# A change to a kernel

A Trainium2 kernel in raw Bass. Each change is traced through the code before it is run; then its result is given, and at the end why.

## The inputs

The reference program's inputs, by name, type and shape:

~~~text
L0_attn_x: float32 [2, 2048, 256]
L0_attn_norm_w: float32 [256]
L0_attn_in_proj_w: float32 [1024, 256]
L0_attn_conv_w: float32 [512, 4]
L0_attn_conv_b: float32 [512]
L0_attn_x_proj_w: float32 [48, 512]
L0_attn_dt_proj_w: float32 [512, 16]
L0_attn_dt_proj_b: float32 [512]
L0_attn_A_log: float32 [512, 16]
L0_attn_D: float32 [512]
L0_attn_out_proj_w: float32 [256, 512]
L0_ffn_w1_w: float32 [1024, 256]
L0_ffn_w1_s: float32 [1024]
L0_ffn_w2_w: float32 [1024, 256]
L0_ffn_w2_s: float32 [1024]
L0_ffn_h1_w: float32 [1024, 1024]
L0_ffn_h1_s: float32 [1024]
L0_ffn_h2_w: float32 [1024, 1024]
L0_ffn_h2_s: float32 [1024]
L0_ffn_w3_w: float32 [256, 1024]
L0_ffn_w3_s: float32 [256]
~~~

## The kernel

This version passes the check below. Parts that the changes do not touch are left out, as marked.

~~~python
from contextlib import ExitStack
import concourse.bass as bass
from concourse import mybir
ALU = mybir.AluOpType
ACT = mybir.ActivationFunctionType
AX = mybir.AxisListType
F32 = mybir.dt.float32
F32R = mybir.dt.float32r
I32 = mybir.dt.int32
P = 128
T = 256
TT = T // P
# ... lines 13 to 15 left out
class Steps:
    def __init__(self, sem, names):
        self.sem, self.names = sem, list(names)
        self.per_chunk = len(self.names)
    def at(self, chunk, name):
        return chunk * self.per_chunk + (2 * self.per_chunk + self.names.index(name) + 1)
    def piece(self, chunk, index):
        return chunk * (16 * self.per_chunk) + index * 16 + (2 * self.per_chunk + 1) * 16
def build(nc, x, in_proj, x_proj, dt_proj, out_proj, w1, w2, h1, h2, w3, cols, w3_s, out):
    B, L, DM = x.shape
    R, DI = dt_proj.shape
    N = (x_proj.shape[1] - R) // 2
    HID = w1.shape[1]
    CONV = 4
    DT, KM, HM = DI // P, DM // P, HID // P
    CHUNKS = B * L // T
    PER_SEQ = L // T
    assert B == 2 and PER_SEQ % 2 == 0 and N % 2 == 0 and (DT, KM, HM, TT) == (4, 2, 8, 2) and DM == T
    at, col_at = 0, {}
# ... lines 35 to 40 left out
    x_out = out.rearrange("b (c t p) d -> (b c) p t d", t=TT, p=P)
    ctx = ExitStack()
    with ctx:
        def sb(name, shape, dt=F32):
            return ctx.enter_context(nc.sbuf_tensor(name, shape, dt))
        def pb(name, shape):
            return ctx.enter_context(nc.psum_tensor(name, shape, F32))
        def sem(name):
            return ctx.enter_context(nc.semaphore(name))
        w_in = sb("w_in", [P, KM, 2 * DI])
        AT_DT, AT_C = 2 * 32, 3 * 32
        XC = AT_C + N
        w_x = sb("w_x", [P, DT, XC])
        w_dt = sb("w_dt", [AT_DT + R, DI])[AT_DT:AT_DT + R, :]
        w_out = sb("w_out", [P, DT, DM])
        w_1 = sb("w_1", [P, KM, HID], F32R)
        w_2 = sb("w_2", [P, KM, HID], F32R)
        w_h1 = sb("w_h1", [P, HM, HID], F32R)
        w_h2 = sb("w_h2", [P, HM, HID], F32R)
        w_3 = sb("w_3", [P, HM, DM], F32R)
        s_3 = sb("s_3", [P, DM])
        col = sb("col", [P, COLS])
        A = sb("A", [P, DT * N])
        ident = sb("ident", [P, P])
# ... lines 65 to 74 stand in the diff
        hn = e_sp[:, 0:2, :]
        hT = e_sp[:, 2:4, :]
        dtx = xdbl[AT_DT:AT_DT + R, :]
        all_stats = sb("stats", [P, 3, TT, 6])
        hstat, tstat, fstat = (all_stats[:, i, :, :] for i in range(3))
        moments = sb("moments", [P, 3, TT, 2])
        hmv, tmv, fmv = (moments[:, i, :, :] for i in range(3))
        hsm = sb("hsm", [P, 12, TT])
        LOADS, PER_LOAD = 8, N // 8
        Bs = sb("Bs", [P, 2, PER_LOAD, T])
        b_rows = nc.dram_tensor("b_rows", [2, N * T], F32, kind="Internal")
        acc = sb("acc", [P, TT, DI])
        S = [sb(f"S{i}", [P, DT, T]) for i in range(3)]
# ... lines 88 to 95 left out
        xt = sb("xt", [P, TT, DM])
        o = sb("o", [P, TT, DM])
        x1_both = sb("x1", [P, 2, TT, DM])
        x1 = [x1_both[:, i, :, :] for i in range(2)]
        xf_hi = sb("xf_hi", [P, KM, T], F32R)
        Rw = sb("Rw", [P, HM, T])
        Ghi = sb("Ghi", [P, HM, T], F32R)
        Glo = sb("Glo", [P, HM, T], F32R)
        xf_lo = sb("xf_lo", [P, KM, T], F32R)
        xfT_hi, xfT_lo = xf_hi[:, :, :], xf_lo[:, :, :]
        mr = [sb(f"mr{i}", [P, 2, TT]) for i in range(2)]
        tsm = sb("tsm", [P, 12, TT])
        fsm = sb("fsm", [P, 6, TT])
        SC = HID
        w_piece = sb("w_piece", [P, 2 * P])
# ... lines 111 to 114 left out
        LAYER_PIECES = HM * HM // 2
        TAIL_PIECES = 2 * HM + LAYER_PIECES
        END_PIECES = LAYER_PIECES + TT * HM
        dA = [pb(f"dA{i}", [P, 2, T]) for i in range(2)]
        sT = [pb(f"sT{i}", [P, DI]) for i in range(TT)]
        hP = [pb(f"hP{i}", [P, 2, T]) for i in range(2)]
        fP = [pb(f"fP{i}", [P, 2, T]) for i in range(2)]
        def c_(name, i, n=1):
            return col[:, col_at[name] + i:col_at[name] + i + n]
        B_ORDER = [(i + HM // 4) % (HM // 2) for i in range(HM // 2)]
        head_vec = Steps(sem("head_vec"),
                         ["x_stats", "x_aggr", "tap0", "tap1", "tap2",
                          "t1", "res", "log1p", "delta"])
        scan_vec = Steps(sem("scan_vec"),
                         [f"{k}{n}" for n in range(N) for k in ("d01_", "d23_")])
        acc_vec = Steps(sem("acc_vec"), [f"y{t}_{n}" for n in range(N) for t in range(TT)])
        tail_vec = Steps(sem("tail_vec"),
                         ["y_d0", "y_d1", "yz0", "yz1", "o_add", "o_stats", "o_aggr", "x_stats", "x_aggr", "xf_lo"] + [f"b{m}" for i in B_ORDER for m in (2 * i, 2 * i + 1)])
        end_vec = Steps(sem("end_vec"),
                        ["stats", "aggr"])
        head_act = Steps(sem("head_act"),
                         ["hn", "hT", "halo", "z0", "z1", "u0", "u1", "cbase", "silu0", "silu1",
                          "zs", "dtx", "ct", "v0", "v1", "e", "l", "first_decay"])
        decay_act = Steps(sem("decay_act"), [f"{k}{n}" for n in range(N) for k in ("e01_", "e23_")])
        carry_act = Steps(sem("carry_act"), [f"h{n}" for n in range(N)])
        tail_act = Steps(sem("tail_act"),
                         ["o_base", "o_norm", "xf", "xf_hi"] + [f"a{m}" for m in range(HM)]
                         + ["silu1", "silu0", "hi0_1", "hi0_0"] + [f"h1_{m}" for m in range(HM - 1)]
                         + ["gelu1_0", f"h1_{HM - 1}", "hi1_0", "gelu1_1", "hi1_1"])
        end_act = Steps(sem("end_act"), [f"h2_{m}" for m in range(HM - 1)]
                        + ["gelu2_0", f"h2_{HM - 1}", "hi2_0", "gelu2_1", "hi2_1", "w3", "norm"])
        head_pe = Steps(sem("head_pe"), ["hT", "z0", "z1", "u0", "u1", "xp", "cT", "d0", "d1"])
        turn_pe = Steps(sem("turn_pe"), [f"t{t}_{n}" for n in range(N) for t in range(TT)])
        tail_pe = Steps(sem("tail_pe"),
                        ["yT0", "yT1", "out", "xfT"] + [f"a{i}" for i in range(HM // 2)] + [f"b{i}" for i in B_ORDER]
                        + [f"h1_{m}" for m in range(HM)])
        end_pe = Steps(sem("end_pe"), [f"h2_{m}" for m in range(HM)] + ["w3"])
        head_pool = Steps(sem("head_pool"), ["first_rate", "X"])
        ROOT = ["minus", "w", "h", "g", "s", "sw", "n", "r", "nmr"]
        head_ln = Steps(sem("head_ln"), ["minus", "w1", "v", "w", "h", "g", "s", "sw", "n", "r", "nmr", "mr"])
        tail_ln = Steps(sem("tail_ln"), [f"{s}_{k}" for s in "ox" for k in ROOT])
        end_ln = Steps(sem("end_ln"), ROOT)
        carry_pool = Steps(sem("carry_pool"), ["low", "high"])
        scan_pool = Steps(sem("scan_pool"), [f"{k}{n}" for n in range(N) for k in ("product", "dBu")])
        tail_pool = Steps(sem("tail_pool"), ["x1", "lo0_1", "lo0_0"])
        end_pool = Steps(sem("end_pool"), ["lo1_0", "lo1_1", "lo2_0", "lo2_1", "out", "sum"])
        xh_in = Steps(sem("xh_in"), ["dma"] * 15 + ["landed"])
        xt_in = Steps(sem("xt_in"), ["dma"] * 15 + ["landed"])
        b_stored = Steps(sem("b_stored"), ["dma"] * 15 + ["landed"])
        b_in = [Steps(sem(f"b_in{i}"), range(LOADS // 2)) for i in range(2)]
        out_stored = Steps(sem("out_stored"), ["dma"] * 15 + ["landed"])
        tail_piece_in = Steps(sem("tail_piece_in"), range(TAIL_PIECES))
# ... lines 167 to 172 stand in the diff
        stage_in = [sem(f"stage_in{i}") for i in range(3)]
        stage_hi = sem("stage_hi")
# ... lines 175 to 186 left out
        def start(eng, *steps):
            for s in steps:
                eng.sem_inc(s.sem, 2 * s.per_chunk)
        def iterate(engine, body):
            body(-1, 1, head=True, prepare=True)
            body(0, 0, scan=True, head=True)
            body(1, 1, scan=True, head=True, tail=True)
            with engine.Fori(0, CHUNKS // 2 - 2) as j:
                body(j * 2 + 2, 0, scan=True, head=True, tail=True, end=True,
                     seq_start=(j * 2 == PER_SEQ - 2), j=j)
                body(j * 2 + 3, 1, scan=True, head=True, tail=True, end=True,
# ... lines 198 to 205 stand in the diff
                return []
            return [s for s in range(len(STAGES))
# ... lines 208 to 219 left out
        def ring(par, use):
            return fP[(par + USES.index(use)) % 2]
        def last_reader(c, use, tail=True, end=True):
            def reader(c, name):
# ... lines 224 to 235 left out
                return (tail_act if name[0] == "a" else tail_vec), c - 1, f"{name[0]}{2 * int(name[1:]) + 1}"
            assert len(USES) % 2 == 1
            at = USES.index(use) - 2
            while at >= 0:
                of_end = USES[at] == "w3" or USES[at].startswith("h2")
                if end if of_end else tail:
# ... lines 242 to 247 stand in the diff
            start(sp, xh_in, xt_in, out_stored, tail_piece_in, end_piece_in)
            sp.sem_inc(tail_piece_in.sem, 30 * TAIL_PIECES)
            sp.sem_inc(end_piece_in.sem, 30 * END_PIECES)
# ... lines 251 to 272 left out
            def tiles_of(layer):
                return layer.rearrange("(q k p) (m n) -> m q p k n", k=2, p=P, n=P)
            pairs = HM // 2
            piece = w_piece[:, :].rearrange("p (k n) -> p k n", k=2)
            def body(c, par, scan=False, head=False, tail=False, end=False, prepare=False,
# ... lines 278 to 314 left out
                if end:
                    sp.wait_ge(end_pool.sem, end_pool.at(c - 2, "sum"))
                    sp.dma_start(x_out[c - 2], x1[par][:, :, :]).then_inc(out_stored.sem, 16)
                if head and not (isinstance(c, int) and c + 2 >= CHUNKS):
                    sp.wait_ge(head_act.sem, head_act.at(c + 1, "hn"))
                    sp.dma_start(xh[:, :, :], x_in[c + 2]).then_inc(xh_in.sem, 16)
                if scan:
                    sp.wait_ge(tail_pool.sem, tail_pool.at(c - 1, "x1"))
                    sp.dma_start(xt[:, :, :], x_in[c]).then_inc(xt_in.sem, 16)
                if prepare:
# ... lines 325 to 334 stand in the diff
                pool.memset(consts[:, i, :], v).then_inc(carry_clear, 1)
            pool.wait_ge(carry_clear, 2 + len(CONSTS))
            pool.memset(w_x[:, :, :], 0.0).then_inc(gaps_clear, 1)
            pool.memset(ones[:, :], 1.0).then_inc(ident_made, 1)
            pool.memset(ident[:, :], 0.0).then_inc(ident_made, 1)
# ... lines 340 to 358 left out
            def normal(steps, c, mark, mv, sm, row):
                w, g, s, m = (sm[:, i, :] for i in range(row + 2, row + 6))
                names = [mark + k for k in ROOT]
                pool.tensor_tensor(m, mv[:, :, 0], minus_one, ALU.mult).then_inc(steps.sem, 1)
                pool.tensor_tensor(w, mv[:, :, 1], ln_eps, ALU.add).then_inc(steps.sem, 1)
                root(steps, c, names[1:8], w, g, s, sm[:, row, :])
                pool.tensor_tensor(sm[:, row + 1, :], m, sm[:, row, :], ALU.mult).then_inc(steps.sem, 1)
# ... lines 366 to 370 left out
                    pool.wait_ge(head_pool.sem, head_pool.at(c, "X"))
# ... lines 372 to 404 left out
                pool.wait_ge(carry_pool.sem, carry_pool.at(c, ("low", "high")[half]))
            def head_step(h, hp, hs, first):
                if hs == 3:
                    pool.wait_ge(head_vec.sem, head_vec.at(h, "x_aggr"))
# ... lines 409 to 420 left out
                    pool.wait_ge(tail_act.sem, tail_act.at(h - 2, "o_base"))
# ... lines 422 to 425 left out
                    pool.wait_ge(head_vec.sem, head_vec.at(h, "delta"))
# ... lines 427 to 445 left out
                    pool.wait_ge(tail_act.sem, tail_act.at(f, "o_norm"))
                    pool.wait_ge(out_stored.sem, out_stored.at(f - 2, "landed"))
# ... lines 448 to 458 left out
                    pool.wait_ge(end_act.sem, end_act.at(g, "w3"))
# ... lines 460 to 468 left out
            def body(c, par, scan=False, head=False, tail=False, end=False, prepare=False,
                     seq_start=None, head_seq_start=None, j=None):
                for hs in range(HALVES):
                    n = hs // 2
                    if scan and hs == 9:
                        carry_in(c, 1, False if seq_start is None else seq_start)
                    if end and hs == 13:
                        end_step(c - 2, par, hs)
                    if tail and hs in (5, 7):
                        tail_step(c - 1, 1 - par, hs)
                    if scan and hs % 2 == 1 and n + 2 < N:
                        front(c, par, n + 2)
                    if end and hs != 13:
                        end_step(c - 2, par, hs)
                    if tail and hs not in (5, 7):
                        tail_step(c - 1, 1 - par, hs)
                    if head:
                        head_step(c + 1, 1 - par, hs, prepare if head_seq_start is None else head_seq_start)
# ... lines 487 to 495 stand in the diff
            def products(dst, lhs, rhs, k):
                for i in range(k):
                    mm = pe.matmul(dst, lhs(i), rhs(i), start=(i == 0), stop=(i == k - 1))
                return mm
            def split_products(dst, w, cols_, hi, lo, ks, used, landed, chunk, piece, second=None):
                last = len(ks) - 1
                if piece is not None and second is not None:
                    pe.wait_ge(*second)
# ... lines 504 to 521 left out
            def turn(c, par, n, t):
                if t == 0:
                    pe.wait_ge(scan_vec.sem, scan_vec.at(c, f"d23_{n}"))
                if n > 0:
                    pe.wait_ge(acc_vec.sem, acc_vec.at(c, f"y{t}_{n - 1}"))
                else:
                    pe.wait_ge(acc_vec.sem, acc_vec.at(c - 1, f"y{t}_{N - 1}"))
                for d in range(DT):
                    mm = pe.transpose(sT[t][:, d * P:(d + 1) * P], S[slot(par, n)][:, d, t * P:(t + 1) * P],
                                      ident[:, :])
                mm.then_inc(turn_pe.sem, 1)
# ... lines 533 to 535 left out
                    pe.wait_ge(head_vec.sem, head_vec.at(h - 1, "delta"))
# ... lines 537 to 577 left out
                    pe.wait_ge(tail_vec.sem, tail_vec.at(f, "xf_lo"))
# ... lines 579 to 586 left out
            def hidden1(f, fp, m, stream):
                second = None
                if m == 0:
                    pe.wait_ge(tail_pool.sem, tail_pool.at(f, "lo0_1"))
                    second = tail_pool.sem, tail_pool.at(f, "lo0_0")
                steps, chunk, name = last_reader(f + 1, f"h1_{m}")
                pe.wait_ge(steps.sem, steps.at(chunk, name))
                piece = 2 * HM + m * (HM // 2)
                split_products(ring(1 - fp, f"h1_{m}")[:, 0, :], w_h1, slice(m * P, (m + 1) * P), Ghi, Glo,
                               [(k + HM // 2) % HM for k in range(HM)],
                               tail_piece_used, tail_piece_in, f, piece if stream else None, second).then_inc(tail_pe.sem, 1)
# ... lines 598 to 629 left out
            def tail_step(f, fp, hs):
# ... lines 631 to 641 left out
                    pe.wait_ge(tail_vec.sem, tail_vec.at(f, "yz1"))
# ... lines 643 to 648 left out
                if hs == 12:
                    pe.wait_ge(tail_act.sem, tail_act.at(f, "xf"))
# ... lines 651 to 656 left out
                    mm.then_inc(tail_pe.sem, 1)
                parts = {15: (0, (0, 1)), 16: (0, (2, 3)), 17: (1, B_ORDER[:2]), 20: (1, B_ORDER[2:])}
                if hs in parts:
                    which, some = parts[hs]
                    with pe.If(some_lo[0] != 0):
                        for i in some:
                            branch(f, fp, which, i, True)
                    with pe.Else():
                        for i in some:
# ... lines 666 to 672 stand in the diff
                            hidden1(f, fp, m, True)
                    with pe.Else():
                        for m in some:
                            hidden1(f, fp, m, False)
            def end_step(g, gp, hs, tail):
# ... lines 678 to 687 left out
            def body(c, par, scan=False, head=False, tail=False, end=False, prepare=False,
                     seq_start=None, head_seq_start=None, j=None):
                for hs in range(HALVES):
# ... lines 691 to 705 left out
                    for s in stages_at(c, hs - 1):
                        pe.wait_ge(stage_marked, s + 1)
                        for i in range(2):
                            mm = pe.matmul(counts, ones[:, :], staging[s % 3][:, i * 2 * T:(i + 1) * 2 * T],
                                           start=(s == 0 and i == 0), stop=(s == len(STAGES) - 1 and i == 1))
                        mm.then_inc(stage_counted, 1)
                    if isinstance(c, int) and c == 1 and hs == 0:
# ... lines 713 to 721 stand in the diff
            act.preload_act_table_set(LN_EXP)
            act.activation(A[:, :], c_("A_log", 0, DT * N), ACT.Exp).then_inc(A_made, 1)
# ... lines 724 to 726 left out
            def round_stage(s):
# ... lines 728 to 730 left out
                act.copy(w[:, k:k + n, :], staging[s % 3].rearrange("p (k n) -> p k n", k=n)).then_inc(stage_hi, 1)
# ... lines 732 to 754 left out
                    act.wait_ge(b_stored.sem, b_stored.at(h, "landed"))
# ... lines 756 to 763 left out
            def normed(dst, src, sm, r):
                for t in range(TT):
                    a = act.activation(dst[:, t, :], src[:, t, :], ACT.Identity,
                                       scale=sm[:, r, t:t + 1], bias=sm[:, r + 1, t:t + 1])
                return a
# ... lines 769 to 818 left out
                    act.wait_ge(b_stored.sem, b_stored.at(h - 1, "landed"))
# ... lines 820 to 864 left out
            def tail_step(f, fp, hs):
                if hs == 2:
                    act.wait_ge(xt_in.sem, xt_in.at(f, "landed"))
                    act.wait_ge(end_pool.sem, end_pool.at(f - 2, "sum"))
                    normed(o, xt, mr[fp], 0).then_inc(tail_act.sem, 1)
                if hs == 6:
                    act.wait_ge(tail_ln.sem, tail_ln.at(f, "o_nmr"))
# ... lines 872 to 878 left out
                if hs in (16, 17):
                    if hs == 16:
                        act.wait_ge(end_pool.sem, end_pool.at(f - 1, "lo2_1"))
                    for i in (2 * hs - 32, 2 * hs - 31):
                        act.wait_ge(tail_pe.sem, tail_pe.at(f, f"a{i}"))
                        for t in range(2):
                            m = 2 * i + t
                            act.activation(Rw[:, m, :], ring(1 - fp, f"a{i}")[:, t, :], ACT.Copy,
                                           scale=c_("w1_s", m)).then_inc(tail_act.sem, 1)
                if hs in (20, 22):
                    half = 1 if hs == 20 else 0
                    rows = slice(half * HM // 2, (half + 1) * HM // 2)
                    if hs == 20:
# ... lines 892 to 903 stand in the diff
                    round_half(f, tail_act, "gelu1_0", 0)
                    gelu(f, tail_act, f"h1_{m}", 1)
                    act.preload_act_table_set(LN_EXP)
            def scaled(c, steps, products, name, m, bank, scale):
                act.wait_ge(products.sem, products.at(c, name))
                act.activation(Rw[:, m, :], bank[:, 0, :], ACT.Copy, scale=scale).then_inc(steps.sem, 1)
            def gelu(c, steps, done, half):
                rows = slice(half * HM // 2, (half + 1) * HM // 2)
                act.wait_ge(steps.sem, steps.at(c, done))
# ... lines 913 to 939 left out
            def body(c, par, scan=False, head=False, tail=False, end=False, prepare=False,
                     seq_start=None, head_seq_start=None, j=None):
                for hs in range(HALVES):
                    n = hs // 2
                    if scan and hs % 2 == 0 and n > 0:
                        keep(c, par, n - 1)
                    if tail and hs == 0:
                        keep(c - 1, 1 - par, N - 1)
                    if scan and hs % 4 == 0 and hs < 24:
                        load_B(c, par, 2 + hs // 4)
                    if scan and n + 1 < N:
                        front(c, par, n + 1, hs % 2)
                    if head and hs >= HALVES - 2:
                        front(c + 1, 1 - par, 0, hs % 2)
                    if end:
                        end_step(c - 2, par, hs)
                    if tail:
                        tail_step(c - 1, 1 - par, hs)
                    if head:
                        head_step(c + 1, 1 - par, hs, prepare if head_seq_start is None else head_seq_start)
                    if hs == 18:
                        silus(c + 1, 1 - par, c - 1, 1 - par, head, tail)
# ... lines 962 to 970 stand in the diff
            def mark_stage(s):
                w, src, k = STAGES[s]
                n = SC // src.shape[1]
# ... lines 974 to 976 left out
            def stats(steps, c, names, src, stat, mv):
                for t in range(TT):
                    a = dve.bn_stats(stat[:, t, :], src[:, t, :])
                a.then_inc(steps.sem, 1)
                dve.wait_ge(steps.sem, steps.at(c, names[0]))
                dve.memset(gate[:, :], 0.0)
                for t in range(TT):
                    a = dve.bn_aggr(mv[:, t, :], stat[:, t, :])
                a.then_inc(steps.sem, 1)
# ... lines 986 to 994 left out
            def gather(c, par, n, t):
                dve.wait_ge(turn_pe.sem, turn_pe.at(c, f"t{t}_{n}"))
                y, w = acc[:, t, :], CT[par][:, t, n:n + 1]
                if n == 0:
                    dve.wait_ge(head_act.sem, head_act.at(c, "ct"))
                    dve.wait_ge(tail_pe.sem, tail_pe.at(c - 1, "yT1"))
                    a = dve.tensor_scalar(y, sT[t][:, :], w, None, ALU.mult)
                else:
                    dve.wait_ge(acc_vec.sem, acc_vec.at(c, f"y{t}_{n - 1}"))
                    a = dve.scalar_tensor_tensor(y, sT[t][:, :], w, y, ALU.mult, ALU.add)
                a.then_inc(acc_vec.sem, 1)
# ... lines 1006 to 1078 left out
            def body(c, par, scan=False, head=False, tail=False, end=False, prepare=False,
                     seq_start=None, head_seq_start=None, j=None):
                for hs in range(HALVES):
# ... lines 1082 to 1107 left out
                    if isinstance(c, int) and c == 0 and hs == HALVES - 1:
                        dve.wait_ge(stage_counted, len(STAGES))
                        dve.tensor_reduce(inexact[:, 0:1], counts, AX.X, ALU.add).then_inc(flag_set, 1)
                        dve.wait_ge(flag_set, 1)
# ... lines 1112 to 1117 stand in the diff
    from concourse import mybir as _mybir
    from concourse.bass_utils import run_bass_kernel_spmd as _run
    p = 128
    a = {k: _np.asarray(v) for k, v in inputs.items()}
    A, F = "L0_attn_", "L0_ffn_"
# ... lines 1123 to 1137 left out
    args = [nc.dram_tensor(k, v.shape, _mybir.dt.from_np(v.dtype), kind="ExternalInput").ap()
            for k, v in arrays.items()]
    args.append(nc.dram_tensor("out_0", a[A + "x"].shape, _mybir.dt.float32, kind="ExternalOutput").ap())
# ... lines 1141 to 1143 left out
~~~

## The check

Each version is built for the chip and then run in the instruction-level simulator with its race detector on. The run must end, and the outputs must be finite and agree with the reference within bounds. A version can fail by a data race, a semaphore race, a deadlock, NaN or inf, wrong values, a read of memory that it has not written, or a refusal by the build. The simulator fills memory that was never written with NaN and refuses most reads of bytes that still belong to an earlier tile.

## Change 1, to the kernel above

~~~diff
--- before.py
+++ after.py
@@ -65,10 +65,12 @@
         ones = sb("ones", [P, 1])
         xh = sb("xh", [P, TT, DM])
         u_ext = sb("u_ext", [P, DT, CONV - 1 + T])
-        uc = [sb(f"uc{i}", [P, DT, T]) for i in range(2)]
-        z = [sb(f"z{i}", [P, DT, T]) for i in range(2)]
-        delta = [sb(f"delta{i}", [P, DT, T]) for i in range(2)]
-        X = [sb(f"X{i}", [P, DT, T]) for i in range(2)]
+        with ExitStack() as until_last:
+            uc, z, delta, X = ([until_last.enter_context(nc.sbuf_tensor(f"{k}0", [P, DT, T], F32))]
+                               for k in ("uc", "z", "delta", "X"))
+        last_set = [sb(f"last{i}", [P, DT, T], F32R) for i in range(4)]
+        for k, tiles in zip(("uc", "z", "delta", "X"), (uc, z, delta, X)):
+            tiles.append(sb(f"{k}1", [P, DT, T]))
         xdbl = sb("xdbl", [XC, T])
         CT = [sb(f"CT{i}", [P, TT, N]) for i in range(2)]
         e_sp = sb("e_sp", [P, DT, T])
@@ -167,6 +169,28 @@
         tail_piece_used = Steps(sem("tail_piece_used"), range(TAIL_PIECES))
         end_piece_in = Steps(sem("end_piece_in"), range(END_PIECES))
         end_piece_used = Steps(sem("end_piece_used"), range(END_PIECES))
+        M = range(HM)
+        last_pe = Steps(sem("last_pe"),
+                        ["yT0", "yT1", "out0", "out1"] + [f"e2_{m}" for m in M[:7]] + ["xfT", "e2_7", "e3"]
+                        + [f"{k}{m}" for m in M for k in "ab"] + [f"f1_{m}" for m in M] + [f"f2_{m}" for m in M]
+                        + ["f3_0", "f3_1"])
+        last_act = Steps(sem("last_act"),
+                         ["o_base", "e1_low", "e1_hi_low", "e1_mid", "e1_hi_mid"]
+                         + [f"e1_{k}{m}" for m in (6, 7) for k in "gh"] + ["e2_g0", "e2_h0", "o_norm"]
+                         + [f"e2_{k}{m}" for m in (1, 2, 3) for k in "gh"] + ["xf"]
+                         + [f"e2_{k}{m}" for m in (4, 5, 6) for k in "gh"] + ["xf_hi", "e2_g7", "e2_h7", "ab_g0"]
+                         + [s for m in M[1:] for s in (f"ab_g{m}", f"ab_h{m - 1}")] + ["ab_h7"]
+                         + [f"f{i}_{k}{m}" for i in (1, 2) for m in M for k in "gh"])
+        last_vec = Steps(sem("last_vec"),
+                         ["y_d0", "y_d1", "yz0", "yz1", "e1_lo6", "e1_lo7", "o_add", "o_stats", "o_aggr", "e2_lo0",
+                          "x1", "x_stats", "x_aggr"] + [f"e2_lo{m}" for m in range(1, 7)] + ["xf_lo", "e2_lo7", "ab_p0"]
+                         + [s for m in M[1:] for s in (f"ab_p{m}", f"ab_lo{m - 1}")]
+                         + ["ab_lo7", "e_scaled", "e_stats", "e_aggr", "f1_lo0", "f1_lo1", "e_norm", "e_sum"]
+                         + [f"f1_lo{m}" for m in M[2:]] + [f"f2_lo{m}" for m in M]
+                         + ["f_scaled", "f_stats", "f_aggr", "f_norm0", "f_sum0", "f_norm1", "f_sum1"])
+        last_pool = Steps(sem("last_pool"), ["e1_lo_low", "e1_lo_mid"])
+        last_ln = Steps(sem("last_ln"), [f"{s}_{k}" for s in "oxef" for k in ROOT])
+        last_stored = sem("last_stored")
         cols_in = sem("cols_in")
         small_in = sem("small_in")
         late_in = sem("late_in")
@@ -198,8 +222,6 @@
                      head_seq_start=(j * 2 == PER_SEQ - 4))
             body(CHUNKS - 2, 0, scan=True, head=True, tail=True, end=True)
             body(CHUNKS - 1, 1, scan=True, tail=True, end=True)
-            body(CHUNKS, 0, tail=True, end=True)
-            body(CHUNKS + 1, 1, end=True)
         HALVES = 2 * N
         def stages_at(c, hs):
             if not isinstance(c, int) or c > 0:
@@ -242,6 +264,31 @@
                     return reader(c, USES[at])
                 at -= 2
             return reader(c - 1, USES[at + len(USES)])
+        LAST = CHUNKS - 1
+        def is_last(f):
+            return isinstance(f, int) and f == LAST - 1
+        LAST_USES = ([f"e2_{m}" for m in M[:7]] + ["xfT", "e2_7"] + [f"{k}{m}" for m in M for k in "ab"]
+                     + [f"f1_{m}" for m in M] + [f"f2_{m}" for m in M])
+        LAST_BANKS = [dA[1][:, :, :]] + [sT[t][:, :].rearrange("p (a b) -> p a b", a=2) for t in range(TT)] + [dA[0][:, :, :]]
+        def last_bank(use):
+            return LAST_BANKS[LAST_USES.index(use) % 4]
+        def last_free(use):
+            i = LAST_USES.index(use) - 4
+            if i < 0:
+                return (last_vec, "o_add") if i == -1 else (last_vec, "yz1")
+            name = LAST_USES[i]
+            if name == "xfT":
+                return last_vec, "xf_lo"
+            if name[0] == "b":
+                return last_vec, f"ab_p{name[1]}"
+            if name[0] == "a":
+                return last_act, f"ab_g{name[1]}"
+            return last_act, f"{name[:3]}h{name[3]}"
+        def last_hi(second, k):
+            return last_set[2 + k // DT][:, k % DT, :] if second else Ghi[:, k, :]
+        def last_lo(second, k):
+            return last_set[k // DT][:, k % DT, :] if second else Glo[:, k, :]
+        e_out, f_out = e_sp[:, 0:2, :], e_sp[:, 2:4, :]
         block = ctx.enter_context(nc.Block())
         @block.sync
         def _(sp):
@@ -325,10 +372,41 @@
                     for s in range(3, len(STAGES)):
                         load_stage(s)
             iterate(sp, body)
-            sp.wait_ge(out_stored.sem, out_stored.at(CHUNKS - 1, "landed"))
+            def stream_end(g):
+                with sp.Fori(0, HM) as m:
+                    for q in range(pairs):
+                        sp.wait_ge(tail_piece_used.sem, tail_piece_used.at(g, TAIL_PIECES - 1))
+                        sp.wait_ge(end_piece_used.sem, end_piece_used.at(g, 0) - 1 + q + m * pairs)
+                        sp.dma_start(piece, tiles_of(h2)[m, q]).then_inc(end_piece_in.sem, 16)
+                for t in range(TT):
+                    with sp.Fori(0, HM) as k:
+                        sp.wait_ge(end_piece_used.sem, end_piece_used.at(g, 0) - 1 + LAYER_PIECES + t * HM + k)
+                        sp.dma_start(w_piece[:, :], w3.rearrange("(k p) n -> k p n", p=P)[k])\
+                          .then_inc(end_piece_in.sem, 16)
+            with sp.If(some_lo[0] != 0):
+                stream_end(LAST - 1)
+                with sp.Fori(0, HM) as m:
+                    for i, w in enumerate((w1, w2)):
+                        sp.wait_ge(end_piece_used.sem, end_piece_used.at(LAST - 1, END_PIECES - 1))
+                        sp.wait_ge(tail_piece_used.sem, tail_piece_used.at(LAST, 0) - 1 + i + m * 2)
+                        sp.dma_start(piece, tiles_of(w)[m, 0]).then_inc(tail_piece_in.sem, 16)
+                with sp.Fori(0, HM) as m:
+                    for q in range(pairs):
+                        sp.wait_ge(tail_piece_used.sem, tail_piece_used.at(LAST, 2 * HM) - 1 + q + m * pairs)
+                        sp.dma_start(piece, tiles_of(h1)[m, q]).then_inc(tail_piece_in.sem, 16)
+                stream_end(LAST)
+            with sp.Else():
+                sp.nop()
+            sp.wait_ge(last_vec.sem, last_vec.at(0, "e_sum"))
+            sp.dma_start(x_out[LAST - 1], x1[0][:, :, :]).then_inc(last_stored, 16)
+            for t in range(TT):
+                sp.wait_ge(last_vec.sem, last_vec.at(0, f"f_sum{t}"))
+                sp.dma_start(x_out[LAST][:, t, :], x1[1][:, t, :]).then_inc(last_stored, 16)
+            sp.wait_ge(out_stored.sem, out_stored.at(LAST - 2, "landed"))
+            sp.wait_ge(last_stored, 16 * (1 + TT))
         @block.gpsimd
         def _(pool):
-            start(pool, head_ln, tail_ln, end_ln, head_pool, carry_pool, scan_pool, tail_pool, end_pool)
+            start(pool, last_pool, last_ln, head_ln, tail_ln, end_ln, head_pool, carry_pool, scan_pool, tail_pool, end_pool)
             pool.memset(carry[:, :, :], 0.0).then_inc(carry_clear, 1)
             pool.memset(zeros[:, :], 0.0).then_inc(carry_clear, 1)
             for i, v in enumerate(CONSTS):
@@ -487,9 +565,23 @@
                     if head and hs >= HALVES - 2:
                         front(c + 1, 1 - par, hs - (HALVES - 2))
             iterate(pool, body)
+            for name, rows, dst, free in (("low", slice(0, 4), last_set[0][:, :, :], (tail_vec, "yz1")),
+                                          ("mid", slice(4, 6), last_set[1][:, 0:2, :], (tail_pe, "out"))):
+                pool.wait_ge(last_act.sem, last_act.at(0, f"e1_hi_{name}"))
+                pool.wait_ge(free[0].sem, free[0].at(LAST - 1, free[1]))
+                hi = last_set[2][:, :, :] if name == "low" else last_set[3][:, 0:2, :]
+                pool.tensor_tensor(dst, Rw[:, rows, :], hi.bitcast(F32), ALU.subtract).then_inc(last_pool.sem, 1)
+            pool.wait_ge(last_vec.sem, last_vec.at(0, "o_aggr"))
+            normal(last_ln, 0, "o_", tmv, tsm, 0)
+            pool.wait_ge(last_vec.sem, last_vec.at(0, "x_aggr"))
+            normal(last_ln, 0, "x_", tmv, tsm, 6)
+            pool.wait_ge(last_vec.sem, last_vec.at(0, "e_aggr"))
+            normal(last_ln, 0, "e_", fmv, fsm, 0)
+            pool.wait_ge(last_vec.sem, last_vec.at(0, "f_aggr"))
+            normal(last_ln, 0, "f_", hmv, hsm, 0)
         @block.tensor
         def _(pe):
-            start(pe, head_pe, turn_pe, tail_pe, end_pe, tail_piece_used, end_piece_used)
+            start(pe, last_pe, head_pe, turn_pe, tail_pe, end_pe, tail_piece_used, end_piece_used)
             pe.wait_ge(ident_made, 3)
             pe.wait_ge(small_in, 16 * SMALL)
             some_lo = [None]
@@ -666,7 +758,7 @@
                             branch(f, fp, which, i, False)
                 if hs in (22, 23):
                     keep_warm(f, fp, 6)
-                if 24 <= hs:
+                if 24 <= hs < (HALVES - 2 if is_last(f) else HALVES):
                     some = (hs - 24,)
                     with pe.If(some_lo[0] != 0):
                         for m in some:
@@ -713,9 +805,131 @@
                         pe.wait_ge(flag_set, 2)
                         some_lo[0] = pe.value_load(some_inexact[0:1, 0:1], min_val=0, max_val=1)
             iterate(pe, body)
+            def both(stream, plain):
+                with pe.If(some_lo[0] != 0):
+                    stream()
+                with pe.Else():
+                    plain()
+            def wait_last(steps, name):
+                pe.wait_ge(steps.sem, steps.at(0, name))
+            def streamed(dst, ks, second, used, landed, chunk, piece):
+                for k in range(ks):
+                    if k % 2 == 0:
+                        pe.wait_ge(landed.sem, landed.piece(chunk, piece + k // 2))
+                    part = w_piece[:, (k % 2) * P:(k % 2 + 1) * P]
+                    hi, lo = ((xfT_hi[:, k, :], xfT_lo[:, k, :]) if ks == KM
+                              else (last_hi(second, k), last_lo(second, k)))
+                    pe.matmul(dst, part, hi.bitcast(F32), start=(k == 0), stop=False)
+                    mm = pe.matmul(dst, part, lo.bitcast(F32), start=False, stop=(k == ks - 1))
+                    if k % 2 == 1:
+                        mm.then_inc(used.sem, 1)
+                pe.wait_ge(used.sem, used.at(chunk, piece + ks // 2 - 1))
+                return pe.nop()
+            def layer_tile(name, w, m, second, ready, used, landed, chunk, piece):
+                dst = last_bank(name)[:, 0, :]
+                wait_last(*last_free(name))
+                def stream():
+                    if m == 0:
+                        for r in ready.values():
+                            wait_last(*r)
+                    streamed(dst, HM, second, used, landed, chunk, piece).then_inc(last_pe.sem, 1)
+                def plain():
+                    for k in range(HM):
+                        if m == 0 and k in ready:
+                            wait_last(*ready[k])
+                        part = w[:, k, m * P:(m + 1) * P]
+                        pe.matmul(dst, part, last_hi(second, k), start=(k == 0), stop=False)
+                        mm = pe.matmul(dst, part, last_lo(second, k), start=False, stop=(k == HM - 1))
+                    mm.then_inc(last_pe.sem, 1)
+                both(stream, plain)
+            def branch_tile(which, m):
+                name = f"{'ab'[which]}{m}"
+                dst = last_bank(name)[:, 0, :]
+                wait_last(*last_free(name))
+                def stream():
+                    streamed(dst, KM, False, tail_piece_used, tail_piece_in, LAST, 2 * m + which)\
+                        .then_inc(last_pe.sem, 1)
+                def plain():
+                    for k in range(KM):
+                        part = (w_1, w_2)[which][:, k, m * P:(m + 1) * P]
+                        pe.matmul(dst, part, xfT_hi[:, k, :], start=(k == 0), stop=False)
+                        mm = pe.matmul(dst, part, xfT_lo[:, k, :], start=False, stop=(k == KM - 1))
+                    mm.then_inc(last_pe.sem, 1)
+                both(stream, plain)
+            def last_layer(g, bank, second, ready, signals):
+                def stream():
+                    for r in ready.values():
+                        wait_last(*r)
+                    for t in range(TT):
+                        tok = slice(t * P, (t + 1) * P)
+                        for k in range(HM):
+                            piece = LAYER_PIECES + t * HM + k
+                            pe.wait_ge(end_piece_in.sem, end_piece_in.piece(g, piece))
+                            pe.matmul(bank[:, t, :], last_hi(second, k)[:, tok].bitcast(F32), w_piece[:, :],
+                                      start=(k == 0), stop=False)
+                            pe.matmul(bank[:, t, :], last_lo(second, k)[:, tok].bitcast(F32), w_piece[:, :],
+                                      start=False, stop=(k == HM - 1)).then_inc(end_piece_used.sem, 1)
+                        pe.wait_ge(end_piece_used.sem, end_piece_used.at(g, LAYER_PIECES + t * HM + HM - 1))
+                        if t in signals:
+                            pe.nop().then_inc(last_pe.sem, 1)
+                def plain():
+                    for t in range(TT):
+                        tok = slice(t * P, (t + 1) * P)
+                        for k in range(HM):
+                            if t == 0 and k in ready:
+                                wait_last(*ready[k])
+                            pe.matmul(bank[:, t, :], last_hi(second, k)[:, tok], w_3[:, k, :],
+                                      start=(k == 0), stop=False)
+                            mm = pe.matmul(bank[:, t, :], last_lo(second, k)[:, tok], w_3[:, k, :],
+                                           start=False, stop=(k == HM - 1))
+                        if t in signals:
+                            mm.then_inc(last_pe.sem, 1)
+                both(stream, plain)
+            for t in range(TT):
+                turn(LAST, 1, N - 1, t)
+            for i in range(2):
+                pe.wait_ge(head_vec.sem, head_vec.at(LAST, "delta"))
+                for t in range(TT):
+                    pe.wait_ge(acc_vec.sem, acc_vec.at(LAST, f"y{t}_{N - 1}"))
+                    for d in range(2):
+                        mm = pe.transpose(hP[i][:, d, t * P:(t + 1) * P],
+                                          acc[:, t, (2 * i + d) * P:(2 * i + d + 1) * P], ident[:, :])
+                mm.then_inc(last_pe.sem, 1)
+            for m in (HM - 2, HM - 1):
+                both(lambda: hidden1(LAST - 1, 0, m, True), lambda: hidden1(LAST - 1, 0, m, False))
+            wait_last(last_vec, "yz1")
+            for t in range(TT):
+                products(dA[0][:, t, :], lambda k: z[1][:, k, t * P:(t + 1) * P],
+                         lambda k: w_out[:, k, :], DT).then_inc(last_pe.sem, 1)
+            e1_ready = {0: (last_pool, "e1_lo_low"), 4: (last_pool, "e1_lo_mid"),
+                        6: (last_vec, "e1_lo6"), 7: (last_vec, "e1_lo7")}
+            for m in range(HM):
+                if m == HM - 1:
+                    wait_last(last_act, "xf")
+                    wait_last(*last_free("xfT"))
+                    for k in range(KM):
+                        for t in range(TT):
+                            mm = pe.transpose(last_bank("xfT")[:, k, t * P:(t + 1) * P],
+                                              o[:, t, k * P:(k + 1) * P], ident[:, :])
+                    mm.then_inc(last_pe.sem, 1)
+                layer_tile(f"e2_{m}", w_h2, m, True, e1_ready, end_piece_used, end_piece_in,
+                           LAST - 1, m * (HM // 2))
+            wait_last(last_act, "e1_h7")
+            last_layer(LAST - 1, fP[0], False, {k: (last_vec, f"e2_lo{k}") for k in range(HM)}, (1,))
+            wait_last(last_vec, "xf_lo")
+            for m in range(HM):
+                branch_tile(0, m)
+                branch_tile(1, m)
+            for m in range(HM):
+                layer_tile(f"f1_{m}", w_h1, m, True, {k: (last_vec, f"ab_lo{k}") for k in range(HM)},
+                           tail_piece_used, tail_piece_in, LAST, 2 * HM + m * (HM // 2))
+            for m in range(HM):
+                layer_tile(f"f2_{m}", w_h2, m, False, {k: (last_vec, f"f1_lo{k}") for k in range(HM)},
+                           end_piece_used, end_piece_in, LAST, m * (HM // 2))
+            last_layer(LAST, fP[1], True, {k: (last_vec, f"f2_lo{k}") for k in range(HM)}, (0, 1))
         @block.scalar
         def _(act):
-            start(act, head_act, decay_act, carry_act, tail_act, end_act, b_stored, b_in[0], b_in[1])
+            start(act, last_act, head_act, decay_act, carry_act, tail_act, end_act, b_stored, b_in[0], b_in[1])
             for landed in b_in:
                 act.sem_inc(landed.sem, 30 * (LOADS // 2))
             act.wait_ge(cols_in, 16)
@@ -892,12 +1106,12 @@
                         act.wait_ge(end_pe.sem, end_pe.at(f - 1, "w3"))
                     act.wait_ge(tail_vec.sem, tail_vec.at(f, f"b{(half + 1) * HM // 2 - 1}"))
                     act.copy(Ghi[:, rows, :], Rw[:, rows, :]).then_inc(tail_act.sem, 1)
-                if 25 <= hs < 32:
+                if 25 <= hs < (31 if is_last(f) else 32):
                     m = hs - 25
                     if m == 0:
                         act.wait_ge(tail_pool.sem, tail_pool.at(f, "lo0_0"))
                     scaled(f, tail_act, tail_pe, f"h1_{m}", m, ring(1 - fp, f"h1_{m}"), c_("h1_s", m))
-                if hs == 31:
+                if hs == 31 and not is_last(f):
                     m = HM - 1
                     gelu(f, tail_act, f"h1_{HM // 2 - 1}", 0)
                     scaled(f, tail_act, tail_pe, f"h1_{m}", m, ring(1 - fp, f"h1_{m}"), c_("h1_s", m))
@@ -962,9 +1176,60 @@
                     for s in stages_at(c, hs):
                         round_stage(s)
             iterate(act, body)
+            def wait_last(steps, name):
+                act.wait_ge(steps.sem, steps.at(0, name))
+            def gelu_tile(done, layer, m, bank, scale, second):
+                act.wait_ge(*done)
+                act.activation(Rw[:, m, :], bank, ACT.Gelu, scale=scale).then_inc(last_act.sem, 1)
+                act.activation(last_hi(second, m), bank, ACT.Gelu, scale=scale).then_inc(last_act.sem, 1)
+            def e2(m):
+                if m == 0:
+                    act.wait_ge(tail_pe.sem, tail_pe.at(LAST - 1, f"h1_{HM - 1}"))
+                    wait_last(last_pool, "e1_lo_mid")
+                    wait_last(last_vec, "e1_lo7")
+                gelu_tile((last_pe.sem, last_pe.at(0, f"e2_{m}")), "e2", m, last_bank(f"e2_{m}")[:, 0, :],
+                          c_("h2_s", m), False)
+            act.wait_ge(xt_in.sem, xt_in.at(LAST, "landed"))
+            act.wait_ge(end_pool.sem, end_pool.at(LAST - 2, "sum"))
+            normed(o, xt, mr[1], 0).then_inc(last_act.sem, 1)
+            act.wait_ge(scan_pool.sem, scan_pool.at(LAST - 1, f"dBu{N - 1}"))
+            for name, a, b, dst in (("low", 0, 4, last_set[2][:, :, :]), ("mid", 4, 6, last_set[3][:, 0:2, :])):
+                act.wait_ge(tail_act.sem, tail_act.at(LAST - 1, f"h1_{b - 1}"))
+                act.activation(Rw[:, a:b, :], Rw[:, a:b, :], ACT.Gelu).then_inc(last_act.sem, 1)
+                wait_last(last_act, f"e1_{name}")
+                act.copy(dst, Rw[:, a:b, :]).then_inc(last_act.sem, 1)
+            for m in (6, 7):
+                gelu_tile((tail_pe.sem, tail_pe.at(LAST - 1, f"h1_{m}")), "e1", m, ring(1, f"h1_{m}")[:, 0, :],
+                          c_("h1_s", m), True)
+            e2(0)
+            wait_last(last_ln, "o_nmr")
+            normed(o, o, tsm, 0).then_inc(last_act.sem, 1)
+            for m in (1, 2, 3):
+                e2(m)
+            wait_last(last_ln, "x_nmr")
+            normed(o, x1[1], tsm, 6).then_inc(last_act.sem, 1)
+            for m in (4, 5, 6):
+                e2(m)
+            wait_last(last_pe, "xfT")
+            act.copy(xfT_hi, last_bank("xfT")[:, :, :]).then_inc(last_act.sem, 1)
+            e2(7)
+            wait_last(last_vec, "e2_lo7")
+            for m in range(HM + 1):
+                if m < HM:
+                    wait_last(last_pe, f"a{m}")
+                    act.activation(Rw[:, m, :], last_bank(f"a{m}")[:, 0, :], ACT.Silu,
+                                   scale=c_("w1_s", m)).then_inc(last_act.sem, 1)
+                if m > 0:
+                    wait_last(last_vec, f"ab_p{m - 1}")
+                    act.copy(last_hi(True, m - 1), Rw[:, m - 1, :]).then_inc(last_act.sem, 1)
+            for i, scale in ((1, "h1_s"), (2, "h2_s")):
+                wait_last(last_vec, "ab_lo7" if i == 1 else "f1_lo7")
+                for m in range(HM):
+                    gelu_tile((last_pe.sem, last_pe.at(0, f"f{i}_{m}")), f"f{i}", m,
+                              last_bank(f"f{i}_{m}")[:, 0, :], c_(scale, m), i == 2)
         @block.vector
         def _(dve):
-            start(dve, head_vec, scan_vec, acc_vec, tail_vec, end_vec)
+            start(dve, last_vec, head_vec, scan_vec, acc_vec, tail_vec, end_vec)
             for half in range(2):
                 dve.memset(dA[half][:, :, :], 0.0).then_inc(gaps_zero, 1)
             dve.wait_ge(cols_in, 16)
@@ -1112,6 +1377,85 @@
                         dve.tensor_scalar(some_inexact[:, :], inexact[:, 0:1], 0.0, None,
                                           ALU.is_gt).then_inc(flag_set, 1)
             iterate(dve, body)
+            def wait_last(steps, name):
+                dve.wait_ge(steps.sem, steps.at(0, name))
+            def low_tile(layer, m, second):
+                wait_last(last_act, f"{layer}_h{m}")
+                dve.tensor_tensor(last_lo(second, m), Rw[:, m, :], last_hi(second, m).bitcast(F32),
+                                  ALU.subtract).then_inc(last_vec.sem, 1)
+            def scaled_out(dst, bank, name):
+                for t in range(TT):
+                    wait_last(last_pe, name[t])
+                    a = dve.tensor_tensor(dst[:, t, :], bank[:, t, :], s_3[:, :], ALU.mult)
+                a.then_inc(last_vec.sem, 1)
+            gather(LAST, 1, N - 2, 1)
+            gather(LAST, 1, N - 1, 0)
+            gather(LAST, 1, N - 1, 1)
+            for i in range(2):
+                wait_last(last_pe, f"yT{i}")
+                for d in (2 * i, 2 * i + 1):
+                    y = hP[i][:, d % 2, :]
+                    a = dve.scalar_tensor_tensor(y, uc[1][:, d, :], c_("D", d), y, ALU.mult, ALU.add)
+                a.then_inc(last_vec.sem, 1)
+            for i in range(2):
+                wait_last(last_vec, f"y_d{i}")
+                dve.tensor_tensor(z[1][:, 2 * i:2 * i + 2, :], hP[i][:, :, :], z[1][:, 2 * i:2 * i + 2, :],
+                                  ALU.mult).then_inc(last_vec.sem, 1)
+            for m in (6, 7):
+                low_tile("e1", m, True)
+            wait_last(last_act, "o_base")
+            for t in range(TT):
+                wait_last(last_pe, f"out{t}")
+                a = dve.tensor_tensor(o[:, t, :], dA[0][:, t, :], o[:, t, :], ALU.add)
+            a.then_inc(last_vec.sem, 1)
+            wait_last(last_vec, "o_add")
+            stats(last_vec, 0, ("o_stats", "o_aggr"), o, tstat, tmv)
+            low_tile("e2", 0, False)
+            wait_last(last_act, "o_norm")
+            dve.wait_ge(out_stored.sem, out_stored.at(LAST - 2, "landed"))
+            dve.tensor_tensor(x1[1][:, :, :], xt[:, :, :], o[:, :, :], ALU.add).then_inc(last_vec.sem, 1)
+            wait_last(last_vec, "x1")
+            stats(last_vec, 0, ("x_stats", "x_aggr"), x1[1], tstat, tmv)
+            for m in range(1, 7):
+                low_tile("e2", m, False)
+            wait_last(last_act, "xf_hi")
+            dve.tensor_tensor(xfT_lo, last_bank("xfT")[:, :, :], xfT_hi.bitcast(F32),
+                              ALU.subtract).then_inc(last_vec.sem, 1)
+            low_tile("e2", 7, False)
+            wait_last(last_pe, "e2_7")
+            for m in range(HM + 1):
+                if m < HM:
+                    wait_last(last_act, f"ab_g{m}")
+                    wait_last(last_pe, f"b{m}")
+                    dve.scalar_tensor_tensor(Rw[:, m, :], last_bank(f"b{m}")[:, 0, :], c_("w2_s", m), Rw[:, m, :],
+                                             ALU.mult, ALU.mult).then_inc(last_vec.sem, 1)
+                if m > 0:
+                    low_tile("ab", m - 1, True)
+            scaled_out(e_out, fP[0], ("e3", "e3"))
+            wait_last(last_vec, "e_scaled")
+            stats(last_vec, 0, ("e_stats", "e_aggr"), e_out, fstat, fmv)
+            for m in (0, 1):
+                low_tile("f1", m, False)
+            wait_last(last_ln, "e_nmr")
+            for t in range(TT):
+                a = dve.tensor_scalar(e_out[:, t, :], e_out[:, t, :], fsm[:, 0, t:t + 1], fsm[:, 1, t:t + 1],
+                                      ALU.mult, ALU.add)
+            a.then_inc(last_vec.sem, 1)
+            wait_last(last_vec, "e_norm")
+            dve.tensor_tensor(x1[0][:, :, :], x1[0][:, :, :], e_out[:, :, :], ALU.add).then_inc(last_vec.sem, 1)
+            for m in range(2, HM):
+                low_tile("f1", m, False)
+            for m in range(HM):
+                low_tile("f2", m, True)
+            scaled_out(f_out, fP[1], ("f3_0", "f3_1"))
+            wait_last(last_vec, "f_scaled")
+            stats(last_vec, 0, ("f_stats", "f_aggr"), f_out, hstat, hmv)
+            wait_last(last_ln, "f_nmr")
+            for t in range(TT):
+                dve.tensor_scalar(f_out[:, t, :], f_out[:, t, :], hsm[:, 0, t:t + 1], hsm[:, 1, t:t + 1],
+                                  ALU.mult, ALU.add).then_inc(last_vec.sem, 1)
+                wait_last(last_vec, f"f_norm{t}")
+                dve.tensor_tensor(x1[1][:, t, :], x1[1][:, t, :], f_out[:, t, :], ALU.add).then_inc(last_vec.sem, 1)
 def kernel(**inputs):
     import numpy as _np
     import concourse.bacc as _bacc
~~~

### Trace

1. Hunks in order.
- 65: `uc0`, `z0`, `delta0`, `X0` are freed, and four F32R tiles `last0..3` [P,4,256] are allocated after them.
- 167: new semaphores `last_pe`, `last_act`, `last_vec`, `last_pool`, `last_ln`, `last_stored`.
- 198: `body(CHUNKS)` and `body(CHUNKS + 1)` are removed.
- 242: bank ring `dA[1]`, `sT[0]`, `sT[1]`, `dA[0]`; `last_free`; `e_out` and `f_out` inside `e_sp`.
- 325: SP weight streaming and the final stores.
- 487: Pool low parts and four `normal` calls.
- 666: PE defers `h1_6` and `h1_7` of LAST-1.
- 713: PE epilogue on `hP`, `dA`, `sT`, `fP`.
- 892: ACT stops at `h1_5` for LAST-1.
- 962: ACT epilogue.
- 1112: DVE epilogue.

2. Constants. `hs - 24` must run over HM = 8 tiles below HALVES, so HALVES = 32 and N = 16. CHUNKS is even, so LAST has parity 1 and LAST-1 has parity 0. Every PSUM tile is 512 fp32 per partition, which is 2 KiB, one bank, and no PSUM tile is added. If the allocator reuses the freed bytes, `last0..3` lie on `uc0`, `z0`, `delta0`, `X0` and SBUF does not grow. The total cannot be formed from the printed lines.

3. Is `last_set` written before it is read, and after the old readers?
- `last2` and `last3[0:2]` are written by `act.copy(dst, ...)` after `scan_pool.at(LAST - 1, dBu15)`. `last3[2:4]` is written by `gelu_tile` for m = 6, 7.
- `last0` is written by Pool after `tail_vec` `yz1` of LAST-1, and `last1[0:2]` after `tail_pe` `out` of LAST-1.
- `last1[2:4]` is written by `low_tile("e1", 6/7)`. That waits `e1_h6`, which follows `tail_pe` `h1_6`, a matmul later than `out`. The Trainium skill's TensorE page states that matmuls start and end in program order.
- The first reader, `e2_0`, waits `e1_ready` at k = 0, 4, 6, 7, which covers all eight hi/lo pairs.

The old readers of `delta0` and `X0` are in lines left out. Each name has a writer before its first read.

4. Do the names match the increments?
- `last_pe`: yT0, yT1, out0, out1, e2_0..6, xfT (issued at m = 7), e2_7, e3 (signals `(1,)`), a0, b0 .. b7, f1, f2, f3_0, f3_1. The code gives this order.
- `last_act`: `gelu_tile` increments twice (g, h). The loop over `HM + 1` yields ab_g0, then ab_g1 and ab_h0, and so on to ab_h7, as listed.
- `last_vec`: `stats` increments twice, and ab_p0, ab_p1, ab_lo0 .. ab_lo7 agree. The tail f_norm0, f_sum0, f_norm1, f_sum1 agrees.
- `last_ln`: `normal` gives minus, seven `root` names, and nmr, which is nine, the length of ROOT.

All waits use chunk 0 plus the `2 * per_chunk` that `start` adds.

5. Removed blocks and their waits. ACT no longer raises `tail_act` past `h1_5` of LAST-1. Its new waits are `h1_3` and `h1_5`, both raised at hs 28 and 30. PE runs hs 24..29, so m = 0..5, and the epilogue adds m = 6, 7, which ACT awaits on `tail_pe`. `last_reader` for those looks two uses back, and `USES` is left out. `turn(LAST, 1, 15, 1)` needs `y1_14`, which `gather(LAST, 1, N - 2, 1)` raises. `out_stored.at(LAST - 2)` comes from `body(LAST)`. `last_stored` is awaited only at 48, the full count of three DMAs. No printed wait is left without an increment.

6. Bank ring. Indices 0, 1, 2 (`dA[1]`, `sT[0]`, `sT[1]`) wait `yz1`, after DVE's last gathers. Index 3 (`dA[0]`) waits `o_add`. xfT (7) waits `e2_h3`, a1 (11) waits `xf_lo`, and f1_0 (25) waits `ab_g6` (index 21). The xfT bank is read by ACT and then by DVE after `xf_hi`. `fP[0]` is written after `e1_h7`, ACT's last read of that ring. The ring holds.

7. The out-projection in `dA[0]`. PE runs `products(dA[0][:, t, :], ...).then_inc(last_pe.sem, 1)` for t = 0 (bytes 0–1023, `out0`) and then for t = 1 (bytes 1024–2047, `out1`), with no wait between them. DVE runs `wait_last(last_pe, f"out{t}")` and then reads `dA[0][:, t, :]`. Is the read for t = 0 ordered against PE's four matmuls for t = 1?
- DVE's waits since its last gathers are yT, `y_d`, `e1_h6`, `e1_h7` and `o_base`. The latest PE event behind them is `h1_7`, which precedes `out0`.
- PE's only wait before these matmuls is `yz1`, which precedes the read.

Nothing orders the two. Both halves are in one bank, on all 128 partitions. The Trainium skill's PSUM page states that a TensorE write and a VectorE read on the same bank and quadrant collide even at disjoint columns, and that guarding must be by bank. The passing code has a single `out` step in `tail_pe`. This is an unordered bank pair.

8. The final layer. `scaled_out(e_out, fP[0], ("e3", "e3"))` waits for the signal after t = 1, so `fP[0]` is safe. `scaled_out(f_out, fP[1], ("f3_0", "f3_1"))` reads `fP[1][:, 0, :]` after `f3_0`. PE then issues 16 matmuls into `fP[1][:, 1, :]`, and `ready` is awaited only when `t == 0`. DVE has just finished `f2_lo7` and is idle at that wait, so the read starts while PE writes the bank. The same fault occurs a second time, with overlap in time close to certain.

9. Remaining SBUF reuse.
- `Rw`: `e2(0)` waits `e1_lo_mid` and `e1_lo7`. The Silu waits `e2_lo7`, and f1 and f2 wait `ab_lo7` and `f1_lo7`.
- `Ghi`: overwritten after `h1_7`, and again after `f1_0`, which follows e3 on PE.
- `last_set`, second use: ACT has waited `a0` and DVE has waited `e2_7`.
- `o`: o_base, o_add, o_norm and xf are chained through `o_nmr` and `x_nmr`.
- `x1[1]`: written after `out_stored.at(LAST - 2)`.
- `e_out`, `f_out`: written by `scaled_out` before `stats` reads them.

Each access has its guard.

10. Operand legality. Pool touches only SBUF. Each new DVE instruction takes at most one tensor input from PSUM, and `y` as input and output is one such input. All PSUM writes are fp32. How the builder treats a freed tensor that is still used cannot be read from the printed lines, and the Trainium skill does not say.

11. Weighing. The counts agree and no deadlock shows. Steps 7 and 8 each leave a VectorE read and TensorE writes on one PSUM bank with no semaphore between them. The missing order holds on every schedule. The `dA[0]` pair comes first in program order, and the `fP[1]` pair is the surer overlap in time. A refusal over the aliased tiles is possible but rests on unseen behaviour and ranks lower. A pass would need a detector that judges PSUM by bytes only. The forecast is a data race, as a PSUM bank conflict.

Verdict before the run: it fails with a data race (chance of passing: 27 in 100).

### Result

The version failed with a data race.

~~~text
PsumBankConflict: PSUM bank conflict (core 0): DVE READ(dA0) and the earlier PE WRITE(dA0) both use PSUM bank 0, partitions 0-31, and nothing orders them: the earlier instruction is PE instruction #8188 and engine DVE is only synchronized with PE instructions through #8184.
Prior Instruction I-10479 :  PE Matmult out=[dt.float32@dA0_set+256:[[512, 128], [1, 256]]] in=[dt.float32@w_out_set+768:[[1024, 128], [1, 256]], dt.float32@z1_set+896:[[1024, 128], [1, 128]]] start_tensor_calc=False stop_tensor_calc=True tile_size=(128, 128) tile_position=(0, 0)  update:S[last_pe]++1
Current Instruction I-16217 : DVE TensorTensor wait:S[last_pe]>=99 out=[dt.float32@o_set:[[512, 128], [1, 256]]] in=[dt.float32@dA0_set:[[512, 128], [1, 256]], dt.float32@o_set:[[512, 128], [1, 256]]] op=AluOpType.add 
~~~

## Trying a fix

Step 7: `S[last_pe]>=99` is 2 * 48 + 3, `out0`; PE #8188, writing `dA0_set+256`, is the last t = 1 matmul, beyond #8184. DVE must await `out1`, at 100. Step 8's `f3_0` wait has the same slip and needs `f3_1`.

~~~diff
--- before.py
+++ after.py
@@ -1406,5 +1406,5 @@
             wait_last(last_act, "o_base")
             for t in range(TT):
-                wait_last(last_pe, f"out{t}")
+                wait_last(last_pe, "out1")
                 a = dve.tensor_tensor(o[:, t, :], dA[0][:, t, :], o[:, t, :], ALU.add)
             a.then_inc(last_vec.sem, 1)
@@ -1448,5 +1448,5 @@
             for m in range(HM):
                 low_tile("f2", m, True)
-            scaled_out(f_out, fP[1], ("f3_0", "f3_1"))
+            scaled_out(f_out, fP[1], ("f3_1", "f3_1"))
             wait_last(last_vec, "f_scaled")
             stats(last_vec, 0, ("f_stats", "f_aggr"), f_out, hstat, hmv)
~~~

Both reads now start after the last matmul into their bank. Counts stay as they are. PE reaches `out1` after `yz1` alone, and `f3_1` after `f2_lo7`, both raised before the new waits, so no cycle arises. No space is added. The remaining risk is a second fault in the long epilogue, such as the reuse of `delta0` and `X0`, whose old readers are left out, or wrong values. The printed guards favour a pass. Chance of passing: 80 in 100.

The patched version passed the check.

The pass bears out the order by bank at `dA[0]`; the patched version was not run on a chip. The patch cures that pair and gives up DVE's overlap on t = 0 with PE's t = 1 matmuls. `out0` and `f3_0` are still raised but no printed wait uses them. The `fP[1]` edit was not tested alone. "after `yz1` alone" is too strong: PE's queue also passes the earlier `turn`, `yT` and `hidden1` waits, and `yz1` is only the last of them. The forecast on `delta0` and `X0` rested on left-out readers.

## Why change 1 failed

The rule cited in step 7 decides the case: accesses by two engines to one bank and quadrant must be ordered, even at disjoint columns. The page cited there reports an error status and wrong reads, so a chip is harmed whenever the accesses overlap (not run on a chip). Before the change `tail_pe` had a single `out` step and `end_pe` a single `w3`; the reader of `out` is left out.

The trace in hindsight. Step 7 decided it: it named the pair in the message. Its phrase that `yz1` is PE's only wait before these matmuls is too strong, since PE passes the `turn`, `yT` and `hidden1` waits earlier; none of them waits for DVE's read of `dA[0]`, so the finding stands. Step 11 put that pair first in program order.

One phrase of step 3 is false: `e2_0` is the first PE reader of `last_set`, not its first reader. Pool reads `last2` and `last3[0:2]` earlier, after `e1_hi_low` and `e1_hi_mid`, and DVE reads `last3[2:4]` after `e1_h6` and `e1_h7`. Each of those reads still follows its write.

Step 3 (old readers of `delta0` and `X0`) and step 5 (`USES`) rested on left-out lines. The patched version passed with both as they were, though the lines stay unseen. Step 10's doubt about the freed tiles is settled, since the build accepted them and the version ran. Between two engines the detector judges PSUM by bank and quadrant, not by bytes. Step 8's `fP[1]` fault was not reached in the failing run, and the patched version orders that read as well.

To carry over. When a change splits one PSUM result into per-slice semaphore steps so that a reader can start early, check whether the slices share a 2 KiB bank on the same 32-partition quadrant. If they do, the reader must wait for the last of those writes, or the writer must wait for the read before it writes the next slice, or the slices need different banks or quadrants.
